# A change to a kernel

A Trainium2 kernel in raw Bass. Each change is traced through the code before it is run; then its result is given, and at the end why.

## The inputs

From the reference program:

~~~python
kernel_name = 'mk_sandwich_d4_jaxref_r8_53e42c'
~~~

The reference program's inputs, by name, type and shape:

~~~text
L0_attn_x: float32 [2, 1024, 512]
L0_attn_Wq: float32 [512, 16, 32]
L0_attn_bq: float32 [16, 32]
L0_attn_Wk: float32 [512, 16, 1]
L0_attn_bk: float32 [16, 1]
L0_attn_Wv: float32 [512, 16, 1]
L0_attn_bv: float32 [16, 1]
L0_ffn_gate_w: float32 [1792, 512]
L0_ffn_gate_su: float32 [1792, 4]
L0_ffn_gate_sv: float32 [4, 512]
L0_ffn_up_w: float32 [1792, 512]
L0_ffn_up_su: float32 [1792, 4]
L0_ffn_up_sv: float32 [4, 512]
L0_ffn_down_w: float32 [512, 1792]
L0_ffn_down_su: float32 [512, 4]
L0_ffn_down_sv: float32 [4, 1792]
L1_attn_Wqkv: float32 [512, 544]
L1_attn_Wo: float32 [512, 512]
L1_ffn_sign: float32 [512, 512]
L1_ffn_scale: float32 []
L2_attn_in_proj_w: float32 [10304, 512]
L2_attn_conv_weight: float32 [6144, 4]
L2_attn_conv_bias: float32 [6144]
L2_attn_dt_bias: float32 [64]
L2_attn_A_log: float32 [64]
L2_attn_D: float32 [64]
L2_attn_norm_weight: float32 [4096]
L2_attn_out_proj_w: float32 [512, 4096]
L2_ffn_scaling0: float32 [512]
L2_ffn_scaling2: float32 [512]
L2_ffn_scaling4: float32 [512]
L2_ffn_bias: float32 [512]
L2_ffn_w1_bits: int32 [512, 512]
L2_ffn_w3_bits: int32 [512, 512]
L3_attn_Wqkv: float32 [512, 384]
L3_attn_bqkv: float32 [384]
L3_attn_Wo: float32 [128, 512]
L3_attn_bo: float32 [512]
L3_ffn_gate_qweight: int32 [64, 1376]
L3_ffn_gate_scales: float16 [4, 1376]
L3_ffn_gate_zeros: int32 [4, 172]
L3_ffn_up_qweight: int32 [64, 1376]
L3_ffn_up_scales: float16 [4, 1376]
L3_ffn_up_zeros: int32 [4, 172]
L3_ffn_down_qweight: int32 [172, 512]
L3_ffn_down_scales: float16 [11, 512]
L3_ffn_down_zeros: int32 [11, 64]
~~~

## The kernel

This version passes the check below. Parts that the changes do not touch are left out, as marked.

~~~python
from contextlib import ExitStack, contextmanager
import numpy as np
import concourse.bass as bass
from concourse import mybir
F32 = mybir.dt.float32
F16 = mybir.dt.float16
I32 = mybir.dt.int32
ALU = mybir.AluOpType
ACT = mybir.ActivationFunctionType
AXX = mybir.AxisListType.X
ds = bass.ds
P = 128
TOK = 2048
NT = TOK // P
NB = 2
TPB = NT // NB
# ... lines 17 to 20 left out
KT = C // P
# ... lines 22 to 26 left out
RANK = 4
# ... lines 28 to 49 left out
def loop(eng, n, *tallies):
    outside = [(t.base, t.off) for t, _ in tallies]
# ... lines 52 to 59 left out
def build(nc, A, start=0, stop=8):
    yb = 1 if start == 0 else 0
    ctx = ExitStack()
    with ctx:
# ... lines 64 to 78 left out
        arena = sb("arena", [P, 38100], F32)
        def carve(at, shape, dt):
            n = int(np.prod(shape))
            words = n if dt in (F32, I32) else n // 2
            v = arena[:, at // 4:at // 4 + words]
# ... lines 84 to 248 left out
        for c in range(4):
            for k in range(KT):
                for m, (h_, l_) in enumerate(((gh, gl), (uh, ul))):
# ... lines 252 to 268 left out
        def steps0():
            steps, made = [], 0
            def chunk(n=1):
                nonlocal made
                for _ in range(n):
# ... lines 274 to 308 left out
            for g in range(NG):
# ... lines 310 to 319 left out
                if g + 1 < NG:
                    add(after, 1, ("qkv", g + 1))
                    for q, part in enumerate(ATTN0[1:]):
# ... lines 323 to 335 left out
                chunk(len(chunks))
                steps += [("tile", g, j) for j in range(GT)]
            return steps
        STEPS0 = steps0()
        w1_rk = sem("w1_rk")
        w1_raw = [sem(f"w1_raw{q}") for q in range(RAW1)]
        w1_fac = sem("w1_fac")
        w1_made = sem("w1_made")
        w1_ps = sem("w1_ps")
        w_eff = sem("w_eff")
        w_hi = sem("w_hi")
        w_lo = sem("w_lo")
        gate_ready = sem("gate_ready")
        up_ready = sem("up_ready")
        silu_ok = sem("silu_ok")
        hid_ok = sem("hid_ok")
        hid_hi = sem("hid_hi")
        hid_lo = sem("hid_lo")
        H2, D2 = 32, 16
        QR = 3 * D2
        HALF = 64
        a2_qs = carve(0, [H2 // 2, TPB * P], F16)
        a2_p = carve(65536, [8, 4 * P], F32)
        a2_wh = carve(122880, [KT, 544], F16)
        a2_wl = carve(127232, [KT, 544], F16)
        a2_oh = carve(90624, [KT, C], F16)
        a2_ol = carve(94720, [KT, C], F16)
        a2_qh = carve(98816, [KT, GW], F16)
        a2_ql = carve(102912, [KT, GW], F16)
        a2_ks = [carve(107008, [TPB * P], F16), carve(133664, [TPB * P], F16)]
        a2_kh = carve(109056, [TPB * P], F16)
        a2_kl = carve(111104, [TPB * P], F16)
        VW = 32
        a2_v = [carve(119072, [TPB, VW], F32), carve(135712, [TPB, VW], F32)]
        a2_mx = carve(90112, [2, 2, H2], F32)
        a2_z = carve(120096, [P], F16)
        a2_p2 = carve(81920, [4, 4 * P], F32)
        a2_ps = [a2_p[:, 0:4], a2_p[:, 4:8], a2_p2]
        a2_ac = [carve(120352, [4 * P], F32), carve(131584, [4 * P], F32)]
        a2_ar = carve(113696, [H2, D2], F32)
        a2_ah = carve(115744, [KT, P], F16)
        a2_al = carve(116768, [KT, P], F16)
        a2_mt = carve(117920, [P], F16)
        a2_rd = carve(118176, [H2], F32)
        a2_cm = carve(32768, [2, 3, P], F16)
        a2_raw = carve(131584, [2, 544], F32)
        a2_rwo = carve(65536, [KT, C], F32)
        a2_in = sem("a2_in")
        a2_whi = sem("a2_whi")
        a2_wlo = sem("a2_wlo")
        a2_khi = sem("a2_khi")
        a2_qhi = sem("a2_qhi")
        a2_dma = sem("a2_dma")
        a2_ms = sem("a2_ms")
        a2_md = sem("a2_md")
        a2_mc = sem("a2_mc")
        a2_mrow = sem("a2_mrow")
        a2_s = sem("a2_s")
        a2_e = sem("a2_e")
        a2_pv = sem("a2_pv")
        a2_ev = sem("a2_ev")
        a2_at = sem("a2_at")
        a2_o = sem("a2_o")
        a2_tr = sem("a2_tr")
        a2_thi = sem("a2_thi")
        a2_tlo = sem("a2_tlo")
        WITHIN2 = (4, 6, 8, 10)
        LAST1 = 3
        KDMA, HDMA = 3 * 2, 3 * 8
        QDMA = KDMA + HDMA * 2
        def max_units(t):
            n = (t + 1) * P
            units = []
            for first, w in ((0, min(n, 512)), (512, n - 512)):
                if w > 0:
                    units += [(g * (H2 // 2) + h, 512 // w, first, w) for h in range(0, H2 // 2, 512 // w)
                              for g in range(2)]
            return units
        def masks2(half, part):
            v = a2_cm[half * HALF:(half + 1) * HALF, (half + part) % 2]
# ... lines 416 to 422 stand in the diff
                 ("x_scale", 19), ("x_norm", 20), ("x", 21), ("hi", 22), ("lo", 23))
        LEAD2 = 7
# ... lines 425 to 454 stand in the diff
            return ring, when
        RING2, WHEN2 = plan2()
        AT2 = {piece: r for r, piece in enumerate(RING2)}
        DONE2 = [max(r for r, piece in enumerate(RING2) if piece[:2] == ("max", p)) for p in range(NT)]
        def tails2():
            at, s = {}, 0
            for p in range(NT - 1):
                s = max(first2[p + 1], s + 23 if p else 0)
                for what, j in TAIL2:
                    at.setdefault(s + j, []).append((what, p))
            return at
        TAILS2 = tails2()
        def steps2():
            steps, r, rows, slot3 = [], 0, 0, -1
            for p, (b, t) in enumerate(SEQ2):
                for i in range(units2[p]):
                    now = first2[p] + i
                    if now > max(TAILS2) and slot3 < WITHIN3 and (now - max(TAILS2)) % 4 == 0:
                        steps.append(("ffn", slot3))
                        slot3 += 1
                    if p == 13 and i == 0:
                        steps.append(("ffn_weights", 0))
                    if p >= EARLY4 and i == 0:
                        steps.append(("piece", p - EARLY4))
# ... lines 479 to 485 stand in the diff
                        steps.append(("tile", p))
                    steps.append(("score", p, i))
                    if i % 4 == 2:
                        if i >= 4:
                            steps.append(("value", p, i // 4 - 1))
                            if i // 4 == t + 1:
                                steps.append(("evacuate", p, 0))
                        elif p:
                            steps.append(("value", p - 1, 2 * SEQ2[p - 1][1] + 1))
                            steps.append(("evacuate", p - 1, 1))
                    steps += TAILS2.get(now, [])
            p = NT - 1
            assert max(TAILS2) < first2[NT]
            steps += [("value", p, 2 * SEQ2[p][1] + 1), ("evacuate", p, 1)]
            ahead = [what for what, _ in TAIL2[:8]]
            for n in range(slot3, len(ENTRY3) + 4):
                steps.append(("ffn", n))
                if n in (LAST3 + 1, LAST3 + 2):
                    steps.append(("piece", NT - EARLY4 + n - LAST3 - 1))
                if n == LAST3 + 3:
                    steps.append(("dt_weights", 0))
                for _ in range(2 if n < LAST3 - 2 else len(ahead)):
                    if ahead:
                        steps.append((ahead.pop(0), p))
            return steps
        EARLY4 = NT - 6
        WITHIN3, LAST3 = 7, 12
        ENTRY3 = list(range(LAST3)) + [None] + list(range(LAST3, NT))
        FIRST3 = NT - 1
        def steps3(t):
            steps = []
            has = lambda e: 0 <= e < len(ENTRY3)
            if has(t - 3):
                steps.append(("hi", t - 3))
            steps.append(("stats", t))
            if has(t - 3):
                steps.append(("lo", t - 3))
            if has(t + 1) and ENTRY3[t + 1] is not None:
                steps.append(("y", t + 1))
            if has(t):
                steps += [("y_scale", t), ("y_norm", t)]
            if has(t - 2):
                steps += [("x_scale", t - 2), ("x_norm", t - 2)]
            if has(t):
                steps.append(("add", t))
            if has(t - 2):
                steps.append(("x_turn", t - 2))
            return steps
        def tile3(e):
            b, t = SEQ2[NT - 1 if ENTRY3[e] is None else ENTRY3[e]]
            return b * TPB + t
        def bank3(e):
            return ps_m if ENTRY3[e] is None else psum[:, e % 2, :]
        STEPS2 = steps2()
        slots2 = [st for st in STEPS2 if st[0] in ("score", "row")]
        SLOT2 = {st: e for e, st in enumerate(slots2)}
        group2 = [first2[p] // 4 for p in range(NT)]
        def paired2():
            left, unit, half = {}, {}, 1
            for what, p, *u in STEPS2:
                if what == "score":
                    half = u[0] % 2
                elif what == "ring" and RING2[p][0] == "max":
                    q, n = RING2[p][1:]
                    rest = left.setdefault(q, list(max_units(SEQ2[q][1])))
                    other = [m for m in rest if m[2] == rest[0][2] and m[0] // (H2 // 2) != half]
                    unit[q, n] = other[0] if other else rest[0]
                    rest.remove(unit[q, n])
                    half = unit[q, n][0] // (H2 // 2)
            return unit
        UNIT2 = paired2()
        s3_raw = carve(122880, [KT, C], F32)
        s3_h = carve(98816, [KT, C], F16)
        s3_l = carve(102912, [KT, C], F16)
        s3_s = carve(122400, [8], F32)
        s3_in = sem("s3_in")
        s3_scale = sem("s3_scale")
        s3_w = sem("s3_w")
        s3_sp = sem("s3_sp")
        s3_eps = sem("s3_eps")
        HS, PS, GS, KC = 64, 64, 8, 4
# ... lines 567 to 628 left out
        m4_wlo = sem("m4_wlo")
# ... lines 630 to 735 left out
        S6 = TPB * P
# ... lines 737 to 750 left out
        a6_ph = carve(57360, [TPB, P], F16)
        a6_pl = carve(59408, [TPB, P], F16)
# ... lines 753 to 788 left out
        def sp_l0_attn(sp):
# ... lines 790 to 792 left out
            row = lambda n, w: A[n].rearrange("a b -> (a b)").rearrange("(o n) -> o n", o=1).broadcast_to([P, w])
            sp.dma_start(b0q.rearrange("p d h -> p (d h)"), row("L0_attn_bq", C)).then_inc(a0_in, 16)
            sp.dma_start(b0[:, D0:2 * D0], row("L0_attn_bk", D0)).then_inc(a0_in, 16)
            sp.dma_start(b0[:, 2 * D0:], row("L0_attn_bv", D0)).then_inc(a0_in, 16)
        def sp_l0(sp):
            load_x(sp, 0)
            sp.wait_ge(w1_made, 2)
            for m, (wide, narrow) in enumerate((("gate_suT", "gate_sv"), ("up_suT", "up_sv"), ("down_sv", "down_suT"))):
                for part in range(3):
                    rows = slice(32 * part + RANK * m, 32 * part + RANK * (m + 1))
                    sp.dma_start(fac_w[rows, :], A[wide]).then_inc(w1_fac, 16)
                    sp.dma_start(fac_n[rows, m, :], A[narrow]).then_inc(w1_fac, 16)
            for i, (m, k, cols, _, _) in enumerate(chunks):
# ... lines 806 to 914 left out
        def rank(pe, i):
            m, k, cols, _, _ = chunks[i]
# ... lines 917 to 1053 left out
                elif what == "maxima":
                    dve.wait_ge(a0_ex, n + 1)
                    nc.vector.tensor_tensor(pv0, lg0, qkv0[:, :, 2 * D0:].unsqueeze(2).broadcast_to([P, GT, D0, D0]),
                                            ALU.mult)
                    ch.mark(nc.vector.tensor_reduce(sm0, lg0, AXX, ALU.add))
                elif what == "weights":
                    ch.wait(ch())
                    nc.vector.reciprocal(sm0, sm0)
                    ch.link(nc.vector.tensor_reduce(o0, pv0, AXX, ALU.add))
                    ch.link(nc.vector.tensor_tensor(o0, o0, sm0, ALU.mult))
                    ch.link(nc.vector.tensor_reduce(sc0[:, 0, :], o0, AXX, ALU.add))
                    ch.mark(nc.vector.tensor_scalar(sc0[:, 0, :], sc0[:, 0, :], 1.0 / D0, None, ALU.mult))
                elif what == "means":
                    ch.wait(ch())
                    ch.link(nc.vector.tensor_tensor(o0, o0, sc0[:, 0, :].unsqueeze(2).broadcast_to([P, GT, D0]),
                                                    ALU.subtract))
                    ch.link(nc.vector.tensor_tensor(sq0, o0, o0, ALU.mult))
                    ch.link(nc.vector.tensor_reduce(sc0[:, 3, :], sq0, AXX, ALU.add))
                    nc.vector.tensor_scalar(sc0[:, 1, :], sc0[:, 3, :], 1.0 / D0, float(EPS), ALU.mult,
                                            ALU.add).then_inc(a0_var, 1)
                elif what == "add":
                    dve.wait_ge(a0_var, 2 * n + 2)
                    ch.link(nc.vector.tensor_tensor(o0, o0, sc0[:, 2, :].unsqueeze(2).broadcast_to([P, GT, D0]), ALU.mult))
                    for j in range(GT):
                        xv = x[:, n * GT + j, :].rearrange("p (d h) -> p d h", h=H0)
                        v = nc.vector.tensor_tensor(xv, xv, o0[:, j, :].unsqueeze(2).broadcast_to([P, D0, H0]), ALU.add)
                    v.then_inc(x_sd0, 1)
                elif what == "up":
                    g, f = n, f[0]
                    i = g * F0 + f
                    dve.wait_ge(up_ready, i + 1)
                    dve.wait_ge(silu_ok, i + 1)
                    if f >= 2:
                        dve.wait_ge(hid_lo, i - 1)
                    nc.vector.scalar_tensor_tensor(out=hd1[:, f % 2, :], in0=ps_g[:, 2 * (f % 2) + 1, :], scalar=ACTS / WS,
                                                   in1=sg1[:, f % 2, :], op0=ALU.mult, op1=ALU.mult).then_inc(hid_ok, 1)
                    if f:
                        dve_l0_low(dve, g, f - 1)
                    if g == 1 and f in WITHIN2:
                        k = WITHIN2.index(f)
                        dve.wait_ge(a2_whi, k + 1)
                        nc.vector.scalar_tensor_tensor(out=a2_wl[:, k, :], in0=a2_raw[:, k % 2, :], scalar=WS,
                                                       in1=a2_wh[:, k, :], op0=ALU.mult, op1=ALU.subtract).then_inc(a2_wlo, 1)
                elif what == "hidden":
                    dve_l0_low(dve, n, F0 - 1)
                elif what == "carry":
                    Tail.dve_lo(dve, entry0("tail", n * GT + GT - 1), n * GT + GT - 1)
                elif what == "tile":
                    j = f[0]
                    i = n * GT + j
                    e = entry0("tail", i)
                    Tail.dve_y_stats(dve, ch, i, j, y_psum(j))
                    Tail.dve_y_scale(dve, ch, i, j)
                    Tail.dve_add(dve, i, i, j)
                    Tail.dve_x(dve, ch, i, e, i, j)
                    if j:
                        Tail.dve_lo(dve, e - 1, i - 1)
        def dve_l0_low(dve, g, f):
            dve.wait_ge(hid_hi, g * F0 + f + 1)
            nc.vector.tensor_tensor(hid_l[:, f, :], hd1[:, f % 2, :], hid_h[:, f, :], ALU.subtract).then_inc(hid_lo, 1)
        def sp_l1_attn(sp):
            sp.wait_ge(w_lo, len(chunks))
            for k in range(KT):
                if k >= 2:
                    sp.wait_ge(a2_wlo, k - 1)
                sp.dma_start(a2_raw[:, k % 2, :], A["L1_attn_Wqkv"][k * P:(k + 1) * P, :]).then_inc(a2_in, 16)
            arena_free(sp, 2)
            sp.dma_start(a2_rwo, A["L1_attn_Wo"].rearrange("(k p) n -> p k n", p=P)).then_inc(a2_in, 16)
            for half in range(2):
                sp.dma_start(a2_qs[row_group(half, QR, 2)], A["alibi_q"][half]).then_inc(a2_in, 16)
                for b in range(NB):
                    sp.dma_start(a2_ks[b][row_group(half, QR, 3)], A["alibi_k"]).then_inc(a2_in, 16)
            sp.dma_start(a2_cm, A["masks"]).then_inc(a2_in, 16)
            held = []
            for what, p, *u in STEPS2:
                if what == "ring":
                    piece = RING2[p]
                    if piece == ("kp", 1, 1):
                        k_rows(sp, p, 1)
                    elif piece == ("qp", 0, 1, KT - 1):
# ... lines 1134 to 1145 stand in the diff
                        sp.dma_start(s3_s[:, 0:1], A["L1_ffn_scale"].broadcast_to([P, 1])).then_inc(s3_scale, 16)
                    sp.wait_ge(a2_e, SLOT2[what, p] + 3)
                    t = SEQ2[p][1]
                    sp.dma_start(a2_qs[QR + 2:HALF + QR + 3:HALF, :, t * P:(t + 1) * P], a2_mt[0:H2]).then_inc(a2_mrow, 16)
                    if held:
                        q_rows(sp, held.pop(), 1)
        def k_rows(eng, r, b):
            eng.wait_ge(a2_md, r + 3)
            for rep, src in enumerate((a2_kh, a2_kl, a2_kh)):
                for half in range(2):
                    eng.dma_start(a2_ks[b][row_group(half, rep * D2, D2)], src[0:D2]).then_inc(a2_dma, 16)
        def q_rows(eng, r, gg, heads=range(8)):
            eng.wait_ge(a2_md, r + 3)
            for h in heads:
                for rep, src in enumerate((a2_qh, a2_qh, a2_ql)):
                    eng.dma_start(a2_qs[row_group(h // 4, rep * D2, D2), h % 4:H2 // 2:4, gg * GW:(gg + 1) * GW],
                                 src[h * D2:(h + 1) * D2]).then_inc(a2_dma, 16)
        def pool_l1_attn(pool):
            s = 2 - start
            pool.wait_ge(consts_ok, 5)
            for what, p, *u in STEPS2:
                if what == "y_sd":
                    q = p % 2
                    pool.wait_ge(y_mv, p + (NT * (s - yb) + 1))
                    nc.gpsimd.tensor_tensor(rs[:, 0, q, 0:1], sd[:, 0, q:q + 1], epsc[:, 4:5], ALU.pow).then_inc(y_sd, 1)
                elif what == "x_sd":
                    q = p % 2
                    pool.wait_ge(x_mv, p + (NT * (s + 1) + 1))
                    nc.gpsimd.tensor_tensor(rs[:, 1, q, 0:1], sd[:, 1, q:q + 1], epsc[:, 4:5], ALU.pow).then_inc(x_sd, 1)
                elif what == "ffn":
                    pool_l1_ffn(pool, p)
        def pe_l1_attn(pe):
            s = 2 - start
            pe.wait_ge(a2_wlo, KT)
            pe.wait_ge(xt_ok, NT * s + TPB)
            def key_unit(out, b, gg):
                cols = slice(b * (TPB * P) + gg * GW, b * (TPB * P) + (gg + 1) * GW)
                for k in range(KT):
                    last = three(pe, out[0:D2, :], a2_wh[:, k, C:C + D2], a2_wl[:, k, C:C + D2],
                                 xt_hi[:, k, cols], xt_lo[:, k, cols], k == 0, k == KT - 1)
                return last
            def value_unit(out, b):
                for t in range(TPB):
                    tok = slice(b * (TPB * P) + t * P, b * (TPB * P) + (t + 1) * P)
                    for k in range(KT):
                        last = three(pe, out[:, t * D2:(t + 1) * D2], xt_hi[:, k, tok], xt_lo[:, k, tok],
                                     a2_wh[:, k, C + D2:], a2_wl[:, k, C + D2:], k == 0, k == KT - 1)
                return last
            def query_unit(out, b, gg, f):
                cols = slice(b * (TPB * P) + gg * GW, b * (TPB * P) + (gg + 1) * GW)
                fc = slice(f * P, (f + 1) * P)
                for k in range(KT):
                    last = three(pe, out, a2_wh[:, k, fc], a2_wl[:, k, fc], xt_hi[:, k, cols], xt_lo[:, k, cols],
                                 k == 0, k == KT - 1)
                return last
            def max_unit(out, p, u):
                b, t = SEQ2[p]
                if u == 0 and p == 0:
                    pe.wait_ge(a2_in, 16 * 12)
                if u == 0 and t in (0, 4):
                    pe.wait_ge(a2_dma, 16 * (b * QDMA + (KDMA + HDMA if t == 0 else QDMA)))
                h0, heads, c, w = UNIT2[p, u]
                half = h0 // (H2 // 2)
                rows = row_group(half, 0, QR + 2)
                diag = c + w == (t + 1) * P
                if diag:
                    by_head = out.rearrange("p (a w) -> p a w", w=512 // heads)
                    for part in range(2):
                        unit, above, below = masks2(half, part)
                        n = P - part * HALF
                        nc.tensor.matmul(by_head[:, :, w - n:w], unit,
                                         above[:, P - n:].unsqueeze(1).broadcast_to([HALF, heads, n]),
                                         start=(part == 0), stop=False, skip_group_check=True)
                for a in range(heads):
                    last = nc.tensor.matmul(out[:, a * w:(a + 1) * w], a2_qs[rows, h0 % (H2 // 2) + a, t * P:(t + 1) * P],
                                            a2_ks[b][rows, c:c + w], start=not diag, stop=True, skip_group_check=True)
                return last
            def score_unit(p, i):
                b, t = SEQ2[p]
                k, h4 = i // 4 % (t + 1), i // 4 // (t + 1) * 4 + i % 4
                e = SLOT2["score", p, i]
                pe.wait_ge(a2_e, max(e, 2))
                out = psum[:, 3 + e % 3, :]
                rows = row_group(h4 % 2, 0, QR + 3)
                last = nc.tensor.matmul(out, a2_ks[b][rows, k * P:(k + 1) * P],
                                        a2_qs[rows, h4 // 2 * 4:h4 // 2 * 4 + 4, t * P:(t + 1) * P], start=True,
                                        stop=(k < t), skip_group_check=(k == t))
                if k == t:
                    for part in range(2):
                        unit, above, below = masks2(h4 % 2, part)
                        n = HALF + part * HALF
                        last = nc.tensor.matmul(out.rearrange("p (h q) -> p h q", h=4)[:, :, 0:n], unit,
# ... lines 1238 to 1240 left out
            def value_units(p, g):
                b, t = SEQ2[p]
                pe.wait_ge(a2_e, SLOT2["score", p, 4 * g + 3] + 3)
# ... lines 1244 to 1248 left out
            for what, p, *u in STEPS2:
                if what == "ring":
                    kind, *piece = RING2[p]
# ... lines 1252 to 1255 left out
                    if RING2[p] == ("kp", 1, 0):
                        pe.wait_ge(xt_ok, NT * (s + 1))
                    make = {"kp": key_unit, "vp": value_unit, "qp": query_unit, "max": max_unit}[kind]
                    make(psum[:, p % 3, :], *piece).then_inc(a2_ms, 1)
                elif what == "row":
                    e = SLOT2[what, p]
                    pe.wait_ge(a2_e, max(e, 2))
                    if SEQ2[p][1] > 3:
                        pe.wait_ge(a2_mc, sum(t > 3 for _, t in SEQ2[:p + 1]))
                    else:
                        pe.wait_ge(a2_md, DONE2[p] + 3)
# ... lines 1267 to 1270 left out
                elif what == "score":
                    score_unit(p, *u)
                elif what == "value":
                    b, t = SEQ2[p]
                    if p == b * TPB and u[0] == 0:
                        pe.wait_ge(a2_md, AT2["vp", b] + 3)
# ... lines 1277 to 1314 left out
        def act_l1_attn(act):
            s = 2 - start
            act.sem_inc(a2_e, 2)
            for what, p, *u in STEPS2:
                if what == "ring" and p == LAST1:
                    Tail.act_hi(act, NT * (s + 1) - 1, NT - 1)
                if what == "ring" and RING2[p] == ("vp", 0):
                    q_rows(act, AT2["qp", 0, 0, KT - 1], 0, range(6, 8))
                    k_rows(act, AT2["kp", 0, 1], 0)
                    act.wait_ge(a2_in, 16 * 12)
                    nc.scalar.activation(a2_oh, a2_rwo, ACT.Copy, scale=WS).then_inc(a2_whi, 1)
                if what == "ring":
                    kind, *piece = RING2[p]
                    bank = psum[:, p % 3, :]
                    if kind == "kp":
                        b, gg = piece
# ... lines 1331 to 1335 left out
                    elif kind == "qp":
                        b, gg, f = piece
# ... lines 1338 to 1341 left out
                elif what == "row":
# ... lines 1343 to 1347 left out
                elif what == "score":
# ... lines 1349 to 1356 left out
                elif what == "evacuate":
                    half, t = u[0], SEQ2[p][1]
# ... lines 1359 to 1368 left out
                elif what == "x_norm":
                    b, t = SEQ2[p]
                    Tail.act_x_norm(act, p + NT * (s + 1), b * TPB + t, p)
                elif what == "hi":
                    b, t = SEQ2[p]
                    act.wait_ge(x_tr, p + (NT * (s + 1) + 1))
                    nc.scalar.activation(xt_hi[:, :, ds((b * TPB + t) * P, P)], ps_m.rearrange("p (k c) -> p k c", k=KT),
# ... lines 1376 to 1378 left out
                elif what == "piece":
# ... lines 1380 to 1384 left out
        def dve_l1_attn(dve, ch):
# ... lines 1386 to 1393 left out
            for what, p, *u in STEPS2:
                if what == "ring" and p == LAST1:
                    Tail.dve_lo(dve, NT * (s + 1) - 1, NT - 1)
                if what == "ring":
                    kind, *piece = RING2[p]
                    bank = psum[:, p % 3, :]
                    if kind == "max":
                        q, unit = piece
                        h0, heads, c, w = UNIT2[q, unit]
# ... lines 1403 to 1406 left out
                    elif kind == "vp":
                        dve.wait_ge(a2_ms, p + 1)
                        nc.vector.tensor_scalar(a2_v[piece[0]][:, :, 0:D2],
                                                bank[:, 0:TPB * D2].rearrange("p (t d) -> p t d", t=TPB), 1.0 / WS, None,
                                                ALU.mult).then_inc(a2_md, 1)
                        if piece[0] == 0:
# ... lines 1413 to 1415 left out
                    elif kind == "kp":
                        kps += 1
                        dve.wait_ge(a2_khi, kps)
                        w = slice(piece[1] * GW, (piece[1] + 1) * GW)
# ... lines 1420 to 1422 left out
                    else:
                        qps += 1
                        dve.wait_ge(a2_qhi, qps)
                        f = piece[2]
                        nc.vector.scalar_tensor_tensor(out=a2_ql[:, f, :], in0=bank, scalar=0.25 / WS, in1=a2_qh[:, f, :],
                                                       op0=ALU.mult, op1=ALU.subtract).then_inc(a2_md, 1)
                elif what == "row" and SEQ2[p][1] > 3:
                    dve.wait_ge(a2_md, DONE2[p] + 3)
# ... lines 1431 to 1458 left out
                elif what == "add":
                    i, q = SEQ2[p][0] * TPB + SEQ2[p][1], p % 2
# ... lines 1461 to 1472 left out
                elif what == "lo":
                    i = SEQ2[p][0] * TPB + SEQ2[p][1]
# ... lines 1475 to 1479 left out
                elif what == "piece":
# ... lines 1481 to 1630 left out
        def sp_piece(sp, i):
            q = FIRST4[i]
            wi = A["m4_wi"].rearrange("g q p n -> p (g q) n")
            sp.dma_start(m4_raw[:, i // 7:i // 7 + 1, 0:SW], wi[:, q:q + 1, :]).then_inc(m4_ri[i // 7], 16)
        def sp_l2_attn(sp):
            sp.wait_ge(a2_at, 2 * NT)
            sp.wait_ge(m4_wlo, 6 + 2)
            for i in (6, 7):
                sp_piece(sp, i)
            row = lambda n: A[n].rearrange("(o n) -> o n", o=1).broadcast_to([P, HS])
            sp.dma_start(m4_dr, A["m4_dt"]).then_inc(m4_cin, 16)
            sp.dma_start(m4_db, row("L2_attn_dt_bias")).then_inc(m4_cin, 16)
            sp.dma_start(m4_na, row("L2_attn_A_log")).then_inc(m4_cin, 16)
# ... lines 1644 to 1648 left out
            def fetch(q, src, at, w):
                sp.dma_start(m4_raw[:, q % 2:q % 2 + 1, 0:w], src[:, ds(at, 1), :]).then_inc(m4_ri[q % 2], 16)
# ... lines 1651 to 1654 left out
            def group(gi):
                for q in range(KT):
                    sp.wait_ge(m4_wlo, gi * QS + (QI + q + 1))
                    fetch(q, wo, gi * KT + q, C)
                if not is_last(gi):
                    sp.wait_ge(m4_nwk, gi + 1)
                    sp.dma_start(m4_pn.unsqueeze(1), A["m4_par"][:, ds(gi + 1, 1), :]).then_inc(m4_pi, 16)
                    for q in range(QI):
                        sp.wait_ge(m4_wlo, gi * QS + (QS + q + 1))
# ... lines 1664 to 1684 left out
        def dve_piece(dve, gi, j):
# ... lines 1686 to 1691 left out
            nc.vector.scalar_tensor_tensor(out=m4_wl[:, wc[0], wc[1]], in0=raw, scalar=w, in1=m4_wh[:, wc[0], wc[1]],
                                           op0=ALU.mult, op1=ALU.subtract).then_inc(m4_wlo, 1)
# ... lines 1694 to 1698 left out
        def dve_first_piece(dve, i):
            q = FIRST4[i]
            if i == 0:
                dve.sem_inc(m4_wlo, 2)
            dve.wait_ge(m4_whi, i + 1)
            w = slice(q // KT * SW, (q // KT + 1) * SW)
            nc.vector.scalar_tensor_tensor(out=m4_wl[:, q % KT, w], in0=m4_raw[:, i // 7, :], scalar=WS,
                                           in1=m4_wh[:, q % KT, w], op0=ALU.mult, op1=ALU.subtract).then_inc(m4_wlo, 1)
# ... lines 1707 to 1995 left out
        def stepped(dve, gi, j):
# ... lines 1997 to 2000 left out
            for q, d in enumerate((m4_dtp, m4_dt2)):
# ... lines 2002 to 2182 left out
        def in_proj(pe, gi, x, q):
            if x == 0 and q == 0:
                pe.wait_ge(m4_wlo, gi * QS + ((QI if isinstance(gi, int) and gi == 0 else KT) + 2))
            if x == 0 and q == 5:
                pe.wait_ge(m4_wlo, gi * QS + (QI + 2))
# ... lines 2188 to 2193 left out
        def decay_sums(pe, gi):
            pe.wait_ge(m4_fk, decay_task(gi) + 1)
            for n, a in enumerate((m4_ah, m4_al)):
# ... lines 2197 to 2255 left out
        def out_proj(pe, gi, j, after=None):
# ... lines 2257 to 2264 left out
            if j == 0:
                pe.wait_ge(m4_wlo, gi * QS + (QS + 2))
# ... lines 2267 to 2272 left out
        def late_steps():
# ... lines 2274 to 2285 left out
            def weights(n):
                for _ in range(n):
# ... lines 2288 to 2384 left out
        def sp_late(sp):
            sp.wait_ge(m4_ok, GS * CG + 1)
            row = lambda n, a, w: A[n][a:a + w].rearrange("(o n) -> o n", o=1).broadcast_to([P, w])
# ... lines 2388 to 2391 left out
            sp.dma_start(s5_s4, row("L2_ffn_scaling4", 0, C)).then_inc(s5_in, 16)
            sp.dma_start(s5_b, row("L2_ffn_bias", 0, C)).then_inc(s5_in, 16)
# ... lines 2394 to 2396 left out
            sp.dma_start(a6_bo, row("L3_attn_bo", 0, C)).then_inc(a6_in, 16)
# ... lines 2398 to 2406 left out
        def pool_late(pool, ch):
            less = {}
            pool.wait_ge(x_back, 32)
            for what, u, *f in STEPS5:
# ... lines 2411 to 2423 left out
                elif what == "w_part":
# ... lines 2425 to 2433 left out
                    else:
                        rows, view, high, low = part7(u)
# ... lines 2436 to 2455 left out
        def act_late(act):
            for what, u, *f in STEPS5:
# ... lines 2458 to 2502 left out
                elif what == "w_open":
# ... lines 2504 to 2506 left out
                    rows, view, _, _ = part7(u)
# ... lines 2508 to 2665 left out
        def pe_late(pe):
            pe.wait_ge(m4_ok, GS * CG + 1)
            for what, u, *f in STEPS5:
# ... lines 2669 to 2731 left out
                elif what == "scores":
                    b, tok = u // TPB, slice(u * P, (u + 1) * P)
# ... lines 2734 to 2745 left out
                elif what == "turn":
# ... lines 2747 to 2749 left out
                    for k in range(TPB):
# ... lines 2751 to 2753 left out
                elif what == "value":
                    b = u // TPB
                    pe.wait_ge(a6_tlo, u + 1)
                    for k in range(TPB):
                        last = three(pe, psum[:, pair(u), 0:P], a6_vh[:, b * TPB + k, :], a6_vl[:, b * TPB + k, :],
                                     a6_ph[:, k, :], a6_pl[:, k, :], k == 0, k == TPB - 1)
# ... lines 2760 to 2785 left out
        def loads7(i):
            return sum(KT if m < 2 else 1 for m, c, rows in pieces7[i % 2:i + 1:2])
        def zeros_in7(i):
            return sum(16 if m < 2 else 32 for m, c, rows in pieces7[i % 2:i + 1:2])
        def part7(i):
            m, c, rows = pieces7[i]
            n = rows * 8
            if m < 2:
                at, w = blocks7[c]
                return n, (lambda t: t[:, 0:KT * w].rearrange("p (k n) -> p k n", k=KT)), (g7, u7)[m][:, :, at:at + w], None
            return n, (lambda t: t[0:n, 0:C]), d7h[0:n, c, :], d7l[0:n, c, :]
        def sp_l3_ffn(sp):
# ... lines 2798 to 2800 left out
            for i, (m, c, rows) in enumerate(pieces7):
# ... lines 2802 to 2804 left out
                if m < 2:
                    at, w = blocks7[c]
                    for k in range(KT):
                        src = qw[16 * k:16 * k + 16, at:at + w].unsqueeze(1).broadcast_to([16, 8, w])
                        sp.dma_start(q7[:, i % 2, k * w:(k + 1) * w], src).then_inc(q7_in[i % 2], 16)
                else:
                    src = qw[16 * c:16 * c + rows, :].unsqueeze(1).broadcast_to([rows, 8, C])
                    sp.dma_start(q7[0:rows * 8, i % 2, 0:C], src).then_inc(q7_in[i % 2], 16)
                if i >= 2:
                    sp.wait_ge(w_eff, W7 + i - 1)
                if m < 2:
                    zs = zeros7_gu[m * KT:(m + 1) * KT, at // 2:(at + w) // 2].unsqueeze(0).broadcast_to([P, KT, w // 2])
# ... lines 2817 to 2844 left out
        def pe_l3_ffn(pe):
# ... lines 2846 to 2859 left out
            for n in range(N7):
# ... lines 2861 to 2866 left out
                for m, (mat, ready) in enumerate(((g7, gate_ready), (u7, up_ready))):
# ... lines 2868 to 2924 left out
        def dve_l3_ffn(dve, ch):
# ... lines 2926 to 2955 left out
            def piece(i):
# ... lines 2957 to 2966 left out
            for n in range(N7 + 2):
# ... lines 2968 to 2983 left out
                if n in BESIDE7:
                    piece(BESIDE7[n])
# ... lines 2986 to 3017 left out
        def _(sp):
# ... lines 3019 to 3029 left out
        def _(pool):
# ... lines 3031 to 3042 left out
        def _(pe):
# ... lines 3044 to 3053 left out
        def _(act):
# ... lines 3055 to 3065 left out
        def _(dve):
# ... lines 3067 to 3126 left out
def lay_out(i):
    t = lambda a: np.ascontiguousarray(np.asarray(a).T)
    cols = lambda a: np.ascontiguousarray(np.asarray(a).reshape(-1, P).T)
    return {
# ... lines 3131 to 3139 left out
        **{f"L3_ffn_{m}_{w}": i[f"L3_ffn_{m}_{w}"] for m in ("gate", "up", "down")
# ... lines 3141 to 3149 left out
def kernel(**inputs):
# ... lines 3151 to 3154 left out
    A = {k: nc.dram_tensor(k, a.shape, mybir.dt.from_np(a.dtype), kind="ExternalInput").ap()
         for k, a in arrays.items()}
    A["out"] = nc.dram_tensor("out", (2, 1024, 512), F32, kind="ExternalOutput").ap()
    build(nc, A)
    return run_bass_kernel_spmd(nc, [arrays], core_ids=[0]).results[0]["out"]
~~~

## The check

Each version is built for the chip and then run in the instruction-level simulator with its race detector on. The run must end, and the outputs must be finite and agree with the reference within bounds. A version can fail by a data race, a semaphore race, a deadlock, NaN or inf, wrong values, a read of memory that it has not written, or a refusal by the build. The simulator fills memory that was never written with NaN and refuses most reads of bytes that still belong to an earlier tile. The race detector takes semaphore waits and drains, with what follows from them, as order. Queue order serves between TensorE's matmuls and transposes, except in the row-tile case below; on another engine it does not order a compute instruction's write after an earlier compute instruction's read, whatever the distance. It also counts as data races, when nothing orders them, two engines on one PSUM bank and 32-partition quadrant, reads included; two matmuls from different row tiles of one tiling mode into one bank and quadrant; and two Pool instructions in which different Q7 cores both read or both write the same 16 partitions, the cores being counted from each operand's start partition. A wait on an engine's compute instruction covers its earlier compute instructions. Most reads of SBUF or PSUM bytes last written under another tensor's name are refused, padding included.

## Change 1, to the kernel above

~~~diff
--- before.py
+++ after.py
@@ -416,7 +416,7 @@
             return v[:, 0, :], v[:, 1, :], v[:, 2, :]
         def row_group(half, first, n):
             return slice(half * HALF + first, half * HALF + first + n)
-        SEQ2 = [(0, t) for t in range(TPB)] + [(1, t) for t in (0, 3, 1, 4, 2, 5, 6, 7)]
+        SEQ2 = [(0, t) for t in range(TPB)] + [(1, t) for t in (0, 3, 2, 1, 4, 5, 6, 7)]
         POS2 = {b * TPB + t: p for p, (b, t) in enumerate(SEQ2)}
         TAIL2 = (("heads0", 1), ("o0", 2), ("heads1", 4), ("o1", 5), ("turn", 7), ("turn_hi", 8), ("turn_lo", 9),
                  ("project", 11), ("y_stats", 13), ("y_sd", 14), ("y_scale", 15), ("y_norm", 16), ("add", 17), ("x_sd", 18),
@@ -425,30 +425,29 @@
         units2 = [8 * (t + 1) for _, t in SEQ2]
         first2 = [sum(units2[:p]) for p in range(NT + 1)]
         def plan2():
-            ring, when = [], []
-            def feed(p, at):
-                us = max_units(SEQ2[p][1])
-                for u in range(len(us)):
-                    ring.append(("max", p, u))
-                    when.append(at(u, len(us)))
-            for piece in [("qp", 0, 0, f) for f in range(KT)] + [("kp", 0, 0), ("kp", 0, 1), ("vp", 0)]:
-                ring.append(piece)
-                when.append(-1)
-            feed(0, lambda u, n: -1)
-            for p in range(NT - 1):
-                b, t = SEQ2[p]
-                start, n = first2[p] - LEAD2, units2[p]
-                if p == TPB - 1:
-                    pieces = [("kp", 1, 0), ("kp", 1, 1)] + [("qp", 1, 0, f) for f in range(KT)] + [("vp", 1)]
-                    for i, piece in enumerate(pieces):
-                        ring.append(piece)
-                        when.append(first2[p] + 3 * i)
-                    start, n = start + n - 8, 8
-                if (b, t) in ((0, 1), (1, 3)):
-                    for f in range(KT):
-                        ring.append(("qp", b, 1, f))
-                        when.append(first2[p] + 2 * f)
-                feed(p + 1, lambda u, m: start + (u + 1) * n / m)
+            ring = []
+            def feed(units, start, n):
+                for i, unit in enumerate(units):
+                    ring.append((max(0, start + (i + 1) * n / len(units)), unit))
+            of_tile = lambda p: [("max", p, u) for u in range(len(max_units(SEQ2[p][1])))]
+            for piece in [("qp", 0, 0, f) for f in range(KT)] + [("kp", 0, 0), ("kp", 0, 1), ("vp", 0)] + of_tile(0):
+                ring.append((-1, piece))
+            for f in range(KT):
+                ring.append((first2[1] + 2 * f, ("qp", 0, 1, f)))
+            for p in range(TPB - 1):
+                feed(of_tile(p + 1), first2[p] - LEAD2, units2[p])
+            for i, piece in enumerate([("kp", 1, 0), ("kp", 1, 1)] + [("qp", 1, 0, f) for f in range(KT)]):
+                ring.append((first2[TPB - 2] + 6 * i, piece))
+            last = TPB - 1
+            ring.append((first2[last] + 3, ("vp", 1)))
+            feed(of_tile(last + 1) + of_tile(last + 2) + of_tile(last + 3), first2[last] - LEAD2, units2[last])
+            for f in range(KT):
+                ring.append((first2[last + 1] + f, ("qp", 1, 1, f)))
+            feed(of_tile(last + 4), first2[last + 1] - LEAD2, 4 * LEAD2)
+            far = [unit for p in range(last + 5, NT) for unit in of_tile(p)]
+            feed(far, first2[last + 1] + 3 * LEAD2, first2[NT - 1] - first2[last + 1] - 4 * LEAD2)
+            ring.sort(key=lambda entry: entry[0])
+            when, ring = [at for at, _ in ring], [unit for _, unit in ring]
             for r in range(len(ring) - 2, -1, -1):
                 if ring[r][0] == "max":
                     when[r] = min(when[r], when[r + 1] - 1 / 1.6 if ring[r + 1][0] == "max" else when[r])
@@ -479,7 +478,10 @@
                     while r < len(RING2) and (WHEN2[r] <= now or RING2[r] == ("max", p, RING2[r][-1])):
                         steps.append(("ring", r))
                         r += 1
-                    while rows < NT and DONE2[rows] < r and (rows <= p or now >= first2[p + 1] - LEAD2 + 1):
+                        if rows < NT and DONE2[rows] + 3 < r:
+                            steps.append(("row", rows))
+                            rows += 1
+                    if rows < NT and rows <= p:
                         steps.append(("row", rows))
                         rows += 1
                     if i == 0:
@@ -1134,12 +1136,13 @@
                         held.append(p)
                     elif piece[0] == "qp" and piece[3] == KT - 1:
                         q_rows(sp, p, piece[2], range(8) if piece[1] else range(6))
+                elif what == "score" and p + 1 >= EARLY4 and u[0] == units2[p] - LEAD2:
+                    if p + 1 < NT:
+                        if p + 1 > EARLY4:
+                            sp.wait_ge(m4_wlo, p + 1 - EARLY4 + 2)
+                        sp_piece(sp, p + 1 - EARLY4)
                 elif what == "row":
-                    if p >= EARLY4:
-                        if p > EARLY4:
-                            sp.wait_ge(m4_wlo, p - EARLY4 + 2)
-                        sp_piece(sp, p - EARLY4)
-                    if p == 11:
+                    if p == 12:
                         sp.wait_ge(a2_md, AT2["qp", 1, 1, KT - 1] + 3)
                         sp.wait_ge(a2_dma, 16 * 2 * QDMA)
                         sp.dma_start(s3_raw, A["L1_ffn_sign"].rearrange("(k p) n -> p k n", p=P)).then_inc(s3_in, 16)
~~~

### Trace

1. Hunks, in order.
 - `SEQ2`: batch 1 goes (0,3,2,1,4,5,6,7), which changes `units2`, `first2` and the tile order of p=10..12.
 - `plan2`: the ring is sorted by time. kp/qp of batch 1 move earlier, vp(1) is at `first2[7]+3`, and qp(1,1) at `first2[8]+f`. Touched: PSUM banks 0..2, `a2_qs`, `a2_ks`, `a2_mx`, `a2_md`, `a2_dma`.
 - `steps2`: a row is emitted four ring entries after its last maximum, or when forced. Touched: `a2_mt`, `a2_mrow`, `SLOT2`.
 - `sp_l1_attn`: `sp_piece` moves from row steps to score steps (`m4_raw`, `m4_wlo`), and the `s3_raw` load moves from row 11 to row 12.

2. Numbers. `units2` is 8,16,24,32,40,48,56,64,8,32,24,16,40,48,56,64. `first2` is 0,8,24,48,80,120,168,224,288,296,328,352,368,408,456,512,576. `max_units` gives 8,16,32,32,40,48,64,64 for t=0..7.

3. Are tile p's maxima in the ring before row p is forced by `rows <= p`? For p=1..7 the feed ends at `first2[p]-7`. Tiles 8..10 share 72 units over 217..281 (0.889 each), so they end at 224, 253 and 281. Tile 11 ends at 309. The far feed starts at 309 with n=512-288-28=196 for 216 units, so tiles 12..15 end near 345, 389, 447 and 505. All precede 368, 408, 456 and 512. Rows 12, 13 and 14 fall near 349, 392 and 451. Row 15 never meets `DONE2 + 3 < r`, as r stops at DONE2+1; the forced line emits it at slot 512 with its maxima already issued. Every row appears once and before its tile.

4. Can the sorted order stall PE? Index 14 is DONE2[0], and row 0 comes once r=18, within tile 1's units, 14 of which have time 0. The qp(0,1) entries at 8, 10, 12, 14 sit among tile 2's maxima, which end at 17, before slot 24. The pull of 1/1.6 alters times only, not ring order. PE's row wait `DONE2[p] + 3` names an entry issued earlier, so no cycle comes from it.

5. `a2_mx` has two parities. Does tile p+2 overwrite before row p is read? Row p comes four entries after DONE2[p], and tile p+1 has at least 8 entries, so row p precedes tile p+2's first maximum. DVE reads that maximum's PSUM only after its `a2_ms`, and PE issued it after the row's matmul. The Trainium skill's TensorE page says matmuls complete in program order, so the row read is over. For t>3 DVE's merge also sits at the row step.

6. Do early query writes hit live `a2_qs` columns? qp(1,0) is at 180..198 and writes columns 0..511. Batch 0 tiles 0..3 finished scoring by slot 80. qp(1,1) is at 288..291, and columns 512..1023 were last read for scores at slot 287. SP's `q_rows` waits `a2_md` for f=3, which follows DVE, `a2_ms` and PE's matmul at 291, later than score 287. The 5 far tiles' maxima start after 309. Max reads rows up to QR+1 and `mrow` writes row QR+2, so those do not meet.

7. `a2_dma` totals: KDMA=6, HDMA=24, QDMA=54. Tile 8's first maximum (slot 217.9) waits 84 DMAs. k rows come at 174 and q rows at 198, which makes exactly 84. The next 24 need qp(1,1) from PE, after that wait. Tile 12 waits 108, issued at 291. Tile 4 waits 54: the held q rows go out at row 2, near slot 20, well before 41. No later increment can stand in for an earlier one.

8. `a2_kh`/`a2_qh` reuse: qp(1,1) writes `a2_qh` at 288 after the DMAs issued at 198. ACT's waiting lines are left out; PE's 84-DMA wait at slot 217 precedes the qp(1,1) matmul, whose completion ACT needs to have data. That orders the reuse, provided ACT waits for that matmul.

9. Inputs: kp(1,0) waits `xt_ok` NT*(s+1), supplied by the tail at ring 3. Tail starts are 288, 311, 334, 357, 380, 408, 456, 512. Tile 8's `hi` at 333 writes batch 1 columns after vp(1) at 227 and qp(1,1) at 291. `max(TAILS2)`=535 is below 576.

10. Accumulator evacuation with the new tile order: evacuate(10,0) is at 342 against heads0(9) at 335; (11,0) at 362 against 358; (12,0) at 390 against 381. evacuate(10,1) is 354 and heads0(10) is 358; evacuate(11,1) is 370, heads0(11) 381. Each tail step follows its own data and precedes the overwrite in step order.

11. `sp_piece`: piece 0 is issued at slot 296+25=321, then 345, 361, 401, 449, 505. The waits are `m4_wlo` 3..7, with pieces converted at 328, 352, 368, 408, 456. For piece 1 the wait 3 is the initial 2 plus piece 0, at 328 before 345. Piece 5 needs piece 4, at 456 before 505. p=15 issues nothing; pieces 6 and 7 keep their wait of 8. For piece 0, SP has passed row 11's wait near 313, which through PE's `a2_md` covers DVE to about 309. The place of `m4_raw` is left out.

12. `s3_raw` covers bytes 122880..131072, the whole of `a2_wh` and most of `a2_wl`. Row 12 is near 349. SP waits `a2_md` of qp(1,1,3), the last ring entry that reads those weights (vp(1) was at 227), and all 108 DMAs. `ffn_weights` is at 408, so SP's load is issued in time.

13. `a2_mt` is single. Earlier, row p+1 always came after step `tile p`; now rows 8, 9 and 10 (about 227, 255, 288) precede tiles 8 and 9. Can ACT overwrite `a2_mt` under an unfinished `mrow` DMA, or can two such DMAs share `a2_mrow`? The deciding ACT lines for `row` are left out. Nothing printed shows them missing a wait on `a2_mrow`, and the verdict does not rest on a guess.

14. Bank use: `max_unit` keeps one half per bank, and `paired2` takes its order from the new steps. Ring bank r%3 and score bank 3+e%3 indexing are derived from the same lists, so a different order renumbers everything consistently.

15. Forecast: every printed count, wait and overwrite order closes. The riskiest new access is the qp(1,1) row DMA into `a2_qs` at 291, closed by `eng.wait_ge(a2_md, r + 3)`. The remaining doubt is the run-ahead of rows over `a2_mt`, whose guard is not printed. A pass is expected.

Verdict before the run: it passes the check (chance of passing: 75 in 100).

### Result

The version passed the check. It also gave the right result on a Trainium2 chip.

## Why change 1 passed

A near version failed with a data race:

~~~text
RaceCondition: Single-core race (core 0)
WRITE(arena) without proper synchronization with prior op READ(arena) which is PE instruction #2730, but this WRITE is only synchronized with PE instructions through #2729.
Prior Instruction I-6406 :  PE Matmult wait:S[a2_md]>=17 out=[dt.float32@psum_set+1536:[[4096, 32], [1, 128]]] in=[dt.float32@ident_set:[[128, 128], [1, 128]], dt.float32@arena_set+22528:[[38100, 128], [1, 32]]] start_tensor_calc=True stop_tensor_calc=True is_transpose=True tile_size=(128, 32) tile_position=(0, 0)  update:S[a2_s]++1
[cut]
~~~

From that version to this one:

~~~diff
--- before.py
+++ after.py
@@ -479,5 +479,8 @@
                         steps.append(("ring", r))
                         r += 1
-                    while rows < NT and DONE2[rows] < r and (rows <= p or DONE2[rows] + 3 < r):
+                        if rows < NT and DONE2[rows] + 3 < r:
+                            steps.append(("row", rows))
+                            rows += 1
+                    if rows < NT and rows <= p:
                         steps.append(("row", rows))
                         rows += 1
~~~

The weak point is `a2_mx`, which has two parities, so tile 2's maxima reuse tile 0's half. Row 0's transpose must be issued on PE before the first maximum of tile 2.

`ring` entries 0..6 are pieces, 7..14 tile 0, 15..30 tile 1, and 31 is tile 2's first maximum. The `1 / 1.6` pull moves entry 31 from 1.5 to about 0, since the 13 maxima before the query piece at 8 end at 7.5. One pass of the `while` at slot 0 therefore takes entries through 31. The near version emitted rows only after that loop, so PE issued entry 31 before row 0.

The message fits. Offset 22528 words is byte 90112, `a2_mx`. `a2_md>=17` is `DONE2[0] + 3`. The write is ordered only through #2729, likely entry 31's matmul, and the transpose is #2730. The writer is cut, so it is likely DVE's maximum for entry 31.

Here `if rows < NT and DONE2[rows] + 3 < r:` stands inside the loop, so row 0 comes at r = 18. Any tile has at least 8 maxima, so row p always precedes tile p+2. DVE's wait on a later PE matmul then covers the transpose. The deciding rules are the checker's (a wait on an engine's compute instruction covers its earlier compute instructions) and the skill page's (matmuls complete in program order).

The trace in hindsight. The forecast was right. Step 5 decided it, though step 15 ranks the query DMA as riskiest.
Steps 1 and 5, "four ring entries after" and "four entries after DONE2[p]": the row follows three further entries (15 to 17 for row 0).
Step 4, "14 of which have time 0": after the pull none is 0; all 16 are below it, and tile 2's first is about 0.
Step 6, "The 5 far tiles": there are four, p = 12..15.
Steps 8, 11 and 13 touch left-out lines. The simulator run reported no race over `a2_mt`; the unseen guard itself stays unshown.

To carry over. When a generated schedule drains several entries in one loop pass, apply every time adjustment first. Then check that a reader step of a two-parity buffer can be emitted inside the pass, before the writer that reuses its half.
